# A change to a kernel

A Trainium2 kernel in raw Bass. Each change is traced through the code before it is run; then its result is given, and at the end why.

## The inputs

From the reference program:

~~~python
kernel_name = 'mk_seq_preln_d1_jaxref_r4_00af31'
~~~

The reference program's inputs, by name, type and shape:

~~~text
L0_attn_x: float32 [4, 2048, 256]
L0_attn_Wq: float32 [256, 256]
L0_attn_bq: float32 [256]
L0_attn_Wk: float32 [256, 256]
L0_attn_bk: float32 [256]
L0_attn_Wv: float32 [256, 256]
L0_attn_bv: float32 [256]
L0_attn_Wo: float32 [256, 256]
L0_attn_bo: float32 [256]
L0_ffn_W_r: float32 [256, 256]
L0_ffn_W_k: float32 [256, 256]
L0_ffn_W_v: float32 [256, 256]
L0_ffn_mu_r: float32 [256]
L0_ffn_mu_k: float32 [256]
~~~

## The kernel

This version passes the check below. Parts that the changes do not touch are left out, as marked.

~~~python
from contextlib import ExitStack
import concourse.bass as bass
from concourse import mybir
F32 = mybir.dt.float32
BF16 = mybir.dt.bfloat16
I32 = mybir.dt.int32
ALU = mybir.AluOpType
ACT = mybir.ActivationFunctionType
AX = mybir.AxisListType
P = 128
B, N, C, H = 4, 2048, 256, 16
D = C // H
KH = C // P
TB = 512
TT = TB // P
BLOCKS = B * N // TB
BPB = N // TB
G = 4
UNITS = B * H // G
QB = N // TB
ITS = UNITS * QB
CH = N // P
KB = N // TB
PARTS = 3
PAIRS = ((0, 0), (1, 0), (2, 0), (0, 1), (1, 1), (0, 2))
SR = len(PAIRS) * D
MR = SR + PARTS
QRING = 4
SCALE = float(D) ** 0.5
EPS = 1e-5
RSQRT_SEED = float(0x5F3759DF)
DMA = 16
class Steps:
    CREDIT = 2
    def __init__(self, sem, names):
        self.sem, self.names = sem, names
    def start(self, eng):
        eng.sem_inc(self.sem, self.CREDIT * len(self.names))
    def done(self, ins):
        ins.then_inc(self.sem, 1)
    def done_alone(self, eng):
        eng.sem_inc(self.sem, 1)
    def value(self, block, name):
        return (block + self.CREDIT) * len(self.names) + self.names.index(name) + 1
    def wait(self, eng, block, name):
        eng.wait_ge(self.sem, self.value(block, name))
LN_STEPS = ([f"stats{t}" for t in range(TT)] + ["all stats"] + [f"meanvar{t}" for t in range(TT)] +
            ["eps", "shift", "seed"] + [f"newton{n}{s}" for n in range(3) for s in "abc"] +
            [f"norm{t}" for t in range(TT)])
def settle(eng, sem):
    eng.sem_inc(sem, 1)
# ... lines 52 to 65 left out
    last = "seed"
# ... lines 67 to 70 left out
        steps.done(dve.scalar_tensor_tensor(out=z, in0=t, scalar=-0.5, in1=ve, op0=ALU.mult, op1=ALU.mult))
        steps.wait(dve, blk, f"newton{n}b")
        steps.done(dve.scalar_tensor_tensor(out=y, in0=z, scalar=1.5, in1=y, op0=ALU.add, op1=ALU.mult))
        last = f"newton{n}c"
# ... lines 75 to 83 left out
def stage_project(nc, psum, x, wqT, wkT, wvT, bq, bk, q_d, k_d, v_d):
    with ExitStack() as ctx:
        def sb(name, shape, dt):
            return ctx.enter_context(nc.sbuf_tensor(name, shape, dt))
        def sem(name):
            return ctx.enter_context(nc.semaphore(name))
        ident = sb("p_ident", [P, P], F32)
# ... lines 91 to 114 left out
        PER_SLOT = 4 + 4
        x_v = x.rearrange("b (m t p) c -> (b m) p t c", p=P, t=TT)
        block = ctx.enter_context(nc.Block())
# ... lines 118 to 153 left out
        def _(pool):
            make_identity(pool, ident, s_id)
        @block.vector
        def _(dve):
            ln.start(dve)
            spl.start(dve)
            def norm(blk, s, turn):
                dve.wait_ge(s_x[s], DMA * (turn + 1))
                layernorm(dve, ln, blk, x_sb[s], xn[s], stats, mv, work)
            def pair(turn, last):
                for s in range(2):
                    blk = turn * 2 + s
                    if not (last and s):
                        norm(blk + 1, 1 - s, turn + s)
                    for j, (n, h) in enumerate(jobs):
                        av.wait(dve, blk, f"part0_{n}{h}")
                        spl.done(dve.tensor_tensor(rest[s][:, j, :], full[s][:, j, :],
                                                   parts[s][:, j, 0, :], ALU.subtract))
                        spl.wait(dve, blk, f"rest_{n}{h}")
                        spl.done(dve.tensor_copy(parts[s][:, j, 1, :], rest[s][:, j, :]))
                        spl.wait(dve, blk, f"part1_{n}{h}")
                        spl.done(dve.tensor_tensor(parts[s][:, j, 2, :], rest[s][:, j, :],
                                                   parts[s][:, j, 1, :], ALU.subtract))
            norm(0, 0, 0)
            with dve.Fori(0, BLOCKS // 2 - 1) as turn:
                pair(turn, False)
            pair(BLOCKS // 2 - 1, True)
# ... lines 181 to 186 left out
            def turned(blk, s):
                ln.wait(te, blk, f"norm{TT - 1}")
                for h in range(KH):
                    for t in range(TT):
                        m = te.transpose(psum[:, h, t * P:(t + 1) * P], xn[s][:, t, h * P:(h + 1) * P],
                                         ident[:, :])
                    pt.done(m)
# ... lines 194 to 221 left out
            def keep_turned(blk, s):
                for h in range(KH):
                    pt.wait(ac, blk, f"turned{h}")
                    act.done(ac.copy(xnT[s][:, h, :], psum[:, h, :]))
# ... lines 226 to 245 left out
def stage_attend(nc, psum, q_d, k_d, v_d, num_d, den_d):
    LEAD = CH + 4
    AHEAD = LEAD - CH
    ST, O, SP, TR = 0, 4, 5, 7
    with ExitStack() as ctx:
        def sb(name, shape, dt):
            return ctx.enter_context(nc.sbuf_tensor(name, shape, dt))
        def sem(name):
            return ctx.enter_context(nc.semaphore(name))
        ks = sb("a_ks", [MR, 2, G, N], BF16)
        qs = sb("a_qs", [MR, QRING, G * TB], BF16)
# ... lines 257 to 260 left out
        ident = sb("a_ident", [P, P], BF16)
        mx = sb("a_mx", [P, G * TT, KB], F32)
        m = sb("a_m", [P, G * TT], F32)
        m_rest = sb("a_mrest", [P, G * TT], F32)
        m_parts = sb("a_mparts", [P, PARTS, G * TT], BF16)
        m_rows = sb("a_mrows", [PARTS * G * TT, P], BF16)
# ... lines 267 to 274 left out
        s_sp = sem("a_s_sp")
        s_mx = sem("a_s_mx")
        s_ch = sem("a_s_ch")
        s_mt = sem("a_s_mt")
        s_mc = sem("a_s_mc")
        s_mr = sem("a_s_mr")
        s_pv = sem("a_s_pv")
        s_oe = sem("a_s_oe")
        s_out = sem("a_s_out")
        s_te, s_sp_gate = sem("a_s_te"), sem("a_s_gate")
        K_INC, Q_INC, V_INC = DMA * len(PAIRS), DMA * len(PAIRS), DMA
        M_INC, OUT_INC = DMA * PARTS, DMA * 2 * G
        CHAIN = 5
        block = ctx.enter_context(nc.Block())
        @block.sync
        def _(sp):
            def load_k(piece):
                dst = ks[:, (piece // G) % 2, piece % G, :]
                for r, (_, a) in enumerate(PAIRS):
                    sp.dma_start(dst[r * D:(r + 1) * D, :],
                                 k_d[piece // H, (piece // (H // KH)) % KH, a,
                                     bass.ds((piece % (H // KH)) * D, D), :]).then_inc(s_k, DMA)
# ... lines 297 to 305 left out
                sp.dma_start(v_in[:, (piece // G) % 2, bass.ds(c, CH // G), :],
                             v_d[piece // G, :, bass.ds(c, CH // G), :]).then_inc(s_v, DMA)
            def rows(it):
                sp.wait_ge(s_mc, it + 1)
                settle(sp, s_sp_gate)
                for a in range(PARTS):
                    sp.dma_start(qs[SR + a:SR + a + 1, it % QRING, :].rearrange("o (n p) -> o n p", p=P),
                                 m_rows[a * G * TT:(a + 1) * G * TT, :]).then_inc(s_mr, DMA)
# ... lines 314 to 321 left out
            def body(it, k, q):
                sp.wait_ge(s_st, it * 2 * CH + 1)
                sp.wait_ge(s_vc, it * CH + CH)
                settle(sp, s_sp_gate)
                if k:
                    load_k(it + G)
                    load_v(it + G)
                else:
                    sp.sem_inc(s_k, K_INC)
                    sp.sem_inc(s_v, V_INC)
                if q:
                    load_q(it + QRING - 1)
                else:
                    sp.sem_inc(s_q, Q_INC)
                if not isinstance(it, int) or it + 1 < ITS:
                    rows(it + 1)
                sp.wait_ge(s_k, K_INC * (it + G + 1))
                settle(sp, s_sp_gate)
                sp.wait_ge(s_v, V_INC * (it + G + 1))
                settle(sp, s_sp_gate)
                sp.wait_ge(s_q, Q_INC * (it + QRING))
                settle(sp, s_sp_gate)
                out(it)
            sp.sem_inc(s_out, DMA)
            for n in range(G):
                load_k(n)
                if n < QRING - 1:
                    load_q(n)
# ... lines 350 to 359 left out
        def _(pool):
            make_identity(pool, ident, s_id)
            pool.wait_ge(s_id, 2)
            pool.memset(v_st[:, :, :, :], 0.0).then_inc(s_one, 1)
            pool.wait_ge(s_one, 1)
            pool.memset(v_st[:, :, :, D:D + 1], 1.0).then_inc(s_one, 1)
            for u in range(2):
                pool.wait_ge(s_one, 2 + u)
                pool.memset(ks[SR:MR, u, :, :], 1.0).then_inc(s_one, 1)
            pool.wait_ge(s_one, 4)
            def copy_v(it, c):
                pool.tensor_copy(v_st[:, c, :, 0:D],
                                 v_in[:, (it // QB) % 2, c, :].rearrange("p (g d) -> p g d", g=G)
                                 ).then_inc(s_vc, 1)
            pool.wait_ge(s_v, V_INC * G)
            for c in range(CH):
                copy_v(0, c)
            with pool.Fori(0, ITS - 1) as it:
                for c in range(CH):
                    if c in (0, CH - CH // G):
                        pool.wait_ge(s_v, V_INC * (it + G + (c > 0)))
                    pool.wait_ge(s_pv, it * CH + c + 3)
                    copy_v(it + 1, c)
        @block.scalar
        def _(ac):
            ac.sem_inc(s_exp, 2)
            ac.sem_inc(s_oe, 1)
            with ac.Fori(0, ITS) as it:
                for c in range(CH):
                    ac.wait_ge(s_pv, it * CH + c + 1)
                    for half in range(2):
                        ac.wait_ge(s_st, it * 2 * CH + 2 * c + half + 1)
                        ac.activation(p_sb[:, c % 2, 2 * half:2 * half + 2, :],
                                      psum[:, ST + 2 * half:ST + 2 * half + 2, :], ACT.Exp,
                                      scale=SCALE).then_inc(s_exp, 1)
                ac.wait_ge(s_pv, it * CH + CH + 2)
                ac.wait_ge(s_out, it * OUT_INC + DMA)
                ac.copy(o_sb[:, :], psum[:, O, :]).then_inc(s_oe, 1)
        def stream(it, c):
            late = c >= CH - AHEAD
            return it + 1 + late, (c + AHEAD) % CH, (LEAD + CH * it + c) * KB
        @block.vector
        def _(dve):
            def reduce(pair, tile):
                for kb in range(KB):
                    dve.wait_ge(s_sp, tile + kb + 1)
                    dve.tensor_reduce(mx[:, pair, kb:kb + 1], psum[:, SP + kb % 2, :], AX.X, ALU.max
                                      ).then_inc(s_mx, 1)
            def chain(blk, tiles):
                dve.wait_ge(s_mx, tiles)
                dve.tensor_reduce(m[:, :], mx[:, :, :], AX.X, ALU.max).then_inc(s_ch, 1)
                dve.wait_ge(s_ch, blk * CHAIN + 1)
                dve.wait_ge(s_mt, blk) if not isinstance(blk, int) or blk else None
                dve.tensor_scalar(m_parts[:, 0, :], m[:, :], -1.0, None, ALU.mult).then_inc(s_ch, 1)
                dve.wait_ge(s_ch, blk * CHAIN + 2)
                dve.scalar_tensor_tensor(out=m_rest[:, :], in0=m[:, :], scalar=-1.0, in1=m_parts[:, 0, :],
                                         op0=ALU.mult, op1=ALU.subtract).then_inc(s_ch, 1)
                dve.wait_ge(s_ch, blk * CHAIN + 3)
                dve.tensor_copy(m_parts[:, 1, :], m_rest[:, :]).then_inc(s_ch, 1)
                dve.wait_ge(s_ch, blk * CHAIN + 4)
                dve.tensor_tensor(m_parts[:, 2, :], m_rest[:, :], m_parts[:, 1, :], ALU.subtract
                                  ).then_inc(s_ch, 1)
            def keep_rows(blk):
                dve.wait_ge(s_mt, blk + 1)
                dve.wait_ge(s_mr, M_INC * blk) if not isinstance(blk, int) or blk else None
                dve.tensor_copy(m_rows[:, :], psum[0:PARTS * G * TT, TR, 0:P // 2].bitcast(BF16)
                                ).then_inc(s_mc, 1)
            def body(it, steps):
                for c in steps:
                    blk, pair, tile = stream(it, c)
                    reduce(pair, tile)
                    if pair == CH - 1:
                        chain(blk, tile + KB)
                    if pair == 1 and c:
                        keep_rows(it + 1)
            for pair in range(CH):
                reduce(pair, pair * KB)
            chain(0, CH * KB)
            keep_rows(0)
            for pair in range(AHEAD):
                reduce(pair, (CH + pair) * KB)
            with dve.Fori(0, ITS - 2) as it:
                body(it, range(CH))
            body(ITS - 2, range(CH - AHEAD))
            keep_rows(ITS - 1)
        @block.tensor
        def _(te):
            def scores(it, c, half):
                te.wait_ge(s_exp, it * 2 * CH + 2 * c + half + 1)
                for g in range(2 * half, 2 * half + 2):
                    mm = te.matmul(psum[:, ST + g, :], ks[0:MR, (it // QB) % 2, g, c * P:(c + 1) * P],
                                   qs[0:MR, it % QRING, g * TB:(g + 1) * TB], start=True, stop=True)
                mm.then_inc(s_st, 1)
            def peak(blk, pair, tile, kbs):
                for kb in kbs:
                    te.wait_ge(s_mx, tile + kb - 1) if not isinstance(tile, int) or tile + kb > 1 else None
                    te.matmul(psum[:, SP + kb % 2, :], qs[0:SR, blk % QRING, pair * P:(pair + 1) * P],
                              ks[0:SR, (blk // QB) % 2, pair // TT, kb * TB:(kb + 1) * TB],
                              start=True, stop=True).then_inc(s_sp, 1)
            def turn(blk):
                te.wait_ge(s_ch, CHAIN * (blk + 1))
                te.wait_ge(s_mc, blk) if not isinstance(blk, int) or blk else None
                settle(te, s_te)
                te.transpose(psum[0:PARTS * G * TT, TR, 0:P // 2].bitcast(BF16),
                             m_parts[:, :, :].rearrange("p a n -> p (a n)"), ident[:, :]).then_inc(s_mt, 1)
            def times_v(it, c):
                te.wait_ge(s_exp, it * 2 * CH + 2 * c + 4)
                te.wait_ge(s_vc, it * CH + c + 1)
                if c == 0:
                    te.wait_ge(s_oe, it + 1)
                for g in range(G):
                    mm = te.matmul(psum[32 * g:32 * g + 32, O, :], v_st[:, c, g, :],
                                   p_sb[:, c % 2, g, :], start=(c == 0), stop=(c == CH - 1))
                mm.then_inc(s_pv, 1)
            def body(it, steps):
                te.wait_ge(s_mr, M_INC * (it + 1))
                for c in range(CH):
                    blk, pair, tile = stream(it, c)
                    ahead = c < steps
                    if ahead and c == 0:
                        te.wait_ge(s_k, K_INC * (it + G))
                    if ahead and pair == 3 * TT:
                        te.wait_ge(s_k, K_INC * (it + G + 1))
                    if ahead and pair == 0:
                        te.wait_ge(s_q, Q_INC * (it + 3))
                    scores(it, c, 0)
                    if ahead:
                        peak(blk, pair, tile, (0,))
                    scores(it, c, 1)
                    if ahead:
                        peak(blk, pair, tile, (1,))
                    if c:
                        times_v(it, c - 1)
                    if ahead:
                        peak(blk, pair, tile, (2, 3))
                    if steps and c == CH - AHEAD:
                        turn(it + 1)
                times_v(it, CH - 1)
            te.sem_inc(s_pv, 2)
            te.wait_ge(s_id, 2)
            te.wait_ge(s_q, Q_INC)
            for n in range(G):
                te.wait_ge(s_k, K_INC * (n + 1))
                for pair in range(TT * n, TT * n + TT):
                    peak(0, pair, pair * KB, range(KB))
            te.wait_ge(s_one, 4)
            te.wait_ge(s_q, Q_INC * (QRING - 1))
            turn(0)
            for pair in range(AHEAD):
                peak(1, pair, (CH + pair) * KB, range(KB))
            with te.Fori(0, ITS - 2) as it:
                body(it, CH)
            body(ITS - 2, CH - AHEAD)
            body(ITS - 1, 0)
def stage_invert(nc, den_d, rden_d):
    W = H * B * N // P
    with ExitStack() as ctx:
        d = ctx.enter_context(nc.sbuf_tensor("i_den", [P, W], F32))
        r = ctx.enter_context(nc.sbuf_tensor("i_rden", [P, W], F32))
        s_in, s_r, s_o = (ctx.enter_context(nc.semaphore(f"i_s_{n}")) for n in ("in", "r", "out"))
        block = ctx.enter_context(nc.Block())
        @block.sync
        def _(sp):
            sp.dma_start(d[:, :], den_d.rearrange("h (a w) -> (h a) w", w=W)).then_inc(s_in, DMA)
            sp.wait_ge(s_r, 1)
            sp.dma_start(rden_d.rearrange("h (a w) -> (h a) w", w=W), r[:, :]).then_inc(s_o, DMA)
            sp.wait_ge(s_o, DMA)
        @block.vector
        def _(dve):
            dve.wait_ge(s_in, DMA)
            dve.reciprocal(r[:, :], d[:, :]).then_inc(s_r, 1)
def stage_mix(nc, psum, x, num_d, rden_d, bv, woT, bo, wrT, wkT, wvT, mu_r, mu_k, out):
    with ExitStack() as ctx:
        def sb(name, shape, dt):
            return ctx.enter_context(nc.sbuf_tensor(name, shape, dt))
        def sem(name):
            return ctx.enter_context(nc.semaphore(name))
        def two(name, shape):
            return [sb(f"m_{name}{s}", shape, F32) for s in range(2)]
        ident = sb("m_ident", [P, P], F32)
        w_sb = {n: sb(f"m_w{n}", [P, KH, C], F32) for n in "orkv"}
        col = {n: sb(f"m_{n}", [P, KH], F32) for n in ("bv", "mr", "mk")}
        bo_sb = sb("m_bo", [P, C], F32)
        x_sb, x1 = two("x", [P, TT, C]), two("x1", [P, TT, C])
        num, rden, hT = two("num", [P, KH, TB]), two("rden", [P, KH, TB]), two("hT", [P, KH, TB])
        xn = sb("m_xn", [P, TT, C], F32)
        xT = two("xT", [P, KH, TB + 1])
        diff = sb("m_diff", [P, KH, TB], F32)
        xr, xk = two("xr", [P, KH, TB]), two("xk", [P, KH, TB])
        kr, ka = sb("m_kr", [P, KH, TB], F32), sb("m_ka", [P, KH, TB], F32)
        gate = two("gate", [P, TT, C])
        y = two("y", [P, TT, C])
        stats = sb("m_stats", [P, TT, 6], F32)
        mv = sb("m_mv", [P, TT, 2], F32)
        work = sb("m_work", [P, 5, TT], F32)
        s_w, s_id, s_gate = sem("m_s_w"), sem("m_s_id"), sem("m_s_gate")
        s_in = [sem(f"m_s_in{s}") for s in range(2)]
        s_out = [sem(f"m_s_out{s}") for s in range(2)]
        HH = H // KH
        N_IN = (HH + 2) * KH
        ln = Steps(sem("m_s_ln"), ["x1"] + LN_STEPS)
        pf = Steps(sem("m_s_pf"), ["proj", "turned0", "turned1"])
        pb_ = Steps(sem("m_s_pb"), ["k", "r", "v"])
        gf = Steps(sem("m_s_gf"), ["h0", "h1", "xb"])
        gb = Steps(sem("m_s_gb"), ["sq", "y"])
        af = Steps(sem("m_s_af"), ["bias0", "bias1", "xT0", "xT1"])
        ab = Steps(sem("m_s_ab"), ["relu", "gate"])
        vb = Steps(sem("m_s_vb"), ["prev", "diff", "xk0", "xk1", "xr0", "xr1"])
        vy = Steps(sem("m_s_vy"), ["gated"])
        NW = 4 + 3 + 1
        x_v = x.rearrange("b (m t p) c -> (b m) p t c", p=P, t=TT)
        out_v = out.rearrange("b (m t p) c -> (b m) p t c", p=P, t=TT)
        block = ctx.enter_context(nc.Block())
        def turns(eng, front, back):
            def one(first, last):
                for n in range(BPB):
                    if not (last and n == BPB - 1):
                        front(first + n + 1, n + 1)
                    back(first + n, n)
            front(0, 0)
            with eng.Fori(0, B - 1) as seq:
                one(seq * BPB, False)
            one((B - 1) * BPB, True)
        def uses(blk):
            return blk // 2
        @block.sync
        def _(sp):
            for n, src in (("o", woT), ("r", wrT), ("k", wkT), ("v", wvT)):
                sp.dma_start(w_sb[n][:, :, :], src.rearrange("(k p) n -> p k n", p=P)).then_inc(s_w, DMA)
            for n, src in (("bv", bv), ("mr", mu_r), ("mk", mu_k)):
                sp.dma_start(col[n][:, :], src).then_inc(s_w, DMA)
            sp.dma_start(bo_sb[:, :], bo.rearrange("(o c) -> o c", o=1).to_broadcast([P, C])
                         ).then_inc(s_w, DMA)
            def front(blk, n):
                s = n % 2
                gf.wait(sp, blk - 2, "xb")
                ln.wait(sp, blk - 2, "x1")
                settle(sp, s_gate)
                tok = bass.ds(blk * TB, TB)
                for k in range(KH):
                    sp.dma_start(num[s][:, k, :], num_d[k * P:(k + 1) * P, tok]).then_inc(s_in[s], DMA)
                    for h in range(HH):
                        sp.dma_start(rden[s][h * D:(h + 1) * D, k, :],
                                     rden_d[k * HH + h:k * HH + h + 1, tok].to_broadcast([D, TB])
                                     ).then_inc(s_in[s], DMA)
                    sp.dma_start(x_sb[s][:, 2 * k:2 * k + 2, :], x_v[blk, :, 2 * k:2 * k + 2, :]
                                 ).then_inc(s_in[s], DMA)
            def back(blk, n):
                gb.wait(sp, blk, "y")
                settle(sp, s_gate)
                sp.dma_start(out_v[blk, :, :, :], y[n % 2][:, :, :]).then_inc(s_out[n % 2], DMA)
            for s in range(2):
                sp.sem_inc(s_out[s], DMA)
            def ahead(blk, n):
                if not (isinstance(blk, int) and blk + 2 >= BLOCKS):
                    front(blk + 2, n)
                back(blk, n)
            front(0, 0)
            front(1, 1)
            with sp.Fori(0, B - 1) as seq:
                for n in range(BPB):
                    ahead(seq * BPB + n, n)
            for n in range(BPB):
                ahead((B - 1) * BPB + n, n)
            for s in range(2):
                sp.wait_ge(s_out[s], DMA * (BLOCKS // 2 + 1))
        @block.gpsimd
        def _(pool):
            gf.start(pool)
            gb.start(pool)
            make_identity(pool, ident, s_id)
            pool.wait_ge(s_w, DMA * NW)
            def front(blk, n):
                s = n % 2
                pool.wait_ge(s_in[s], DMA * N_IN * (uses(blk) + 1))
                for k in range(KH):
                    pf.wait(pool, blk - 2, "proj")
                    gf.done(pool.tensor_tensor(hT[s][:, k, :], num[s][:, k, :], rden[s][:, k, :], ALU.mult))
                gf.done(pool.tensor_tensor(x_sb[s][:, :, :], x_sb[s][:, :, :],
                                           bo_sb[:, :].unsqueeze(1).to_broadcast([P, TT, C]), ALU.add))
            def back(blk, n):
                s = n % 2
                ab.wait(pool, blk, "relu")
                pb_.wait(pool, blk - 1, "v")
                gb.done(pool.tensor_tensor(ka[:, :, :], kr[:, :, :], kr[:, :, :], ALU.mult))
                vy.wait(pool, blk, "gated")
                gb.done(pool.tensor_tensor(y[s][:, :, :], y[s][:, :, :], x1[s][:, :, :], ALU.add))
            turns(pool, front, back)
        @block.scalar
        def _(ac):
            af.start(ac)
            ab.start(ac)
            ac.wait_ge(s_w, DMA * NW)
            def front(blk, n):
                s = n % 2
                for k in range(KH):
                    gf.wait(ac, blk, f"h{k}")
                    af.done(ac.activation(hT[s][:, k, :], hT[s][:, k, :], ACT.Identity,
                                          bias=col["bv"][:, k:k + 1]))
                for k in range(KH):
                    pf.wait(ac, blk, f"turned{k}")
                    vb.wait(ac, blk - 1, "prev")
                    af.done(ac.copy(xT[s][:, k, 1:TB + 1], psum[:, 2 + k, :]))
            def back(blk, n):
                s = n % 2
                pb_.wait(ac, blk, "k")
                gb.wait(ac, blk - 1, "sq")
                ab.done(ac.activation(kr[:, :, :], psum[:, 4:6, :], ACT.Relu))
                pb_.wait(ac, blk, "r")
                vy.wait(ac, blk - 2, "gated")
                ab.done(ac.activation(gate[s][:, :, :].rearrange("p t c -> p (t c)"),
                                      psum[:, 6:8, :].rearrange("p a c -> p (a c)"), ACT.Sigmoid))
            turns(ac, front, back)
        @block.vector
        def _(dve):
            for steps in (ln, vb, vy):
                steps.start(dve)
            dve.wait_ge(s_w, DMA * NW)
            def front(blk, n):
                s = n % 2
                pf.wait(dve, blk, "proj")
                gf.wait(dve, blk, "xb")
                gb.wait(dve, blk - 2, "y")
                ln.done(dve.tensor_tensor(x1[s][:, :, :].rearrange("p t c -> p (t c)"),
                                          psum[:, 0:2, :].rearrange("p a c -> p (a c)"),
                                          x_sb[s][:, :, :].rearrange("p t c -> p (t c)"), ALU.add))
                ln.wait(dve, blk, "x1")
                pf.wait(dve, blk - 1, "turned1")
                layernorm(dve, ln, blk, x1[s], xn, stats, mv, work)
                af.wait(dve, blk, "xT1")
                if n % BPB == 0:
                    vb.done(dve.memset(xT[s][:, :, 0:1], 0.0))
                else:
                    vb.done(dve.tensor_copy(xT[s][:, :, 0:1], xT[1 - s][:, :, TB:TB + 1]))
                vb.wait(dve, blk, "prev")
                vb.done(dve.tensor_tensor(diff[:, :, :], xT[s][:, :, 1:TB + 1], xT[s][:, :, 0:TB],
                                          ALU.subtract))
                vb.wait(dve, blk, "diff")
                pb_.wait(dve, blk - 2, "r")
                for name, dst, mu in (("xk", xk, "mk"), ("xr", xr, "mr")):
                    for k in range(KH):
                        vb.done(dve.scalar_tensor_tensor(out=dst[s][:, k, :], in0=diff[:, k, :],
                                                         scalar=col[mu][:, k:k + 1], in1=xT[s][:, k, 0:TB],
                                                         op0=ALU.mult, op1=ALU.add))
            def back(blk, n):
                s = n % 2
                pb_.wait(dve, blk, "v")
                ab.wait(dve, blk, "gate")
                dve.wait_ge(s_out[s], DMA * (uses(blk) + 1))
                vy.done(dve.tensor_tensor(y[s][:, :, :].rearrange("p t c -> p (t c)"),
                                          psum[:, 4:6, :].rearrange("p a c -> p (a c)"),
                                          gate[s][:, :, :].rearrange("p t c -> p (t c)"), ALU.mult))
            turns(dve, front, back)
        @block.tensor
        def _(te):
            pf.start(te)
            pb_.start(te)
            te.wait_ge(s_w, DMA * NW)
            te.wait_ge(s_id, 2)
            def by_token(bank, lhsT, w, steps):
                for t in range(TT):
                    for k in range(KH):
                        mm = te.matmul(psum[:, bank + t // 2, (t % 2) * C:(t % 2 + 1) * C],
                                       lhsT[:, k, t * P:(t + 1) * P], w[:, k, :],
                                       start=(k == 0), stop=(k == KH - 1))
                steps.done(mm)
            def proj(blk, n):
                af.wait(te, blk, "bias1")
                ln.wait(te, blk - 1, "x1")
                by_token(0, hT[n % 2], w_sb["o"], pf)
            def turned(blk, n):
                ln.wait(te, blk, f"norm{TT - 1}")
                af.wait(te, blk - 1, "xT1")
                for h in range(KH):
                    for t in range(TT):
                        mm = te.transpose(psum[:, 2 + h, t * P:(t + 1) * P], xn[:, t, h * P:(h + 1) * P],
                                          ident[:, :])
                    pf.done(mm)
            def products(blk, n):
                s = n % 2
                vb.wait(te, blk, "xk1")
                vy.wait(te, blk - 1, "gated")
                for h in range(KH):
                    for k in range(KH):
                        mm = te.matmul(psum[:, 4 + h, :], w_sb["k"][:, k, h * P:(h + 1) * P], xk[s][:, k, :],
                                       start=(k == 0), stop=(k == KH - 1))
                pb_.done(mm)
                vb.wait(te, blk, "xr1")
                ab.wait(te, blk - 1, "gate")
                by_token(6, xr[s], w_sb["r"], pb_)
            def value(blk, n):
                gb.wait(te, blk, "sq")
                by_token(4, ka, w_sb["v"], pb_)
            pending = []
            def front(blk, n):
                proj(blk, n)
                if isinstance(blk, int) and blk == 0:
                    turned(blk, n)
                else:
                    pending.append((blk, n))
            def back(blk, n):
                products(blk, n)
                if pending:
                    turned(*pending.pop())
                value(blk, n)
            turns(te, front, back)
def build(nc, a):
    dram = nc.dram_tensor
    q_d = dram("q_parts", (BLOCKS, KH, PARTS, P, TB), BF16).ap()
    k_d = dram("k_parts", (B, KH, PARTS, P, N), BF16).ap()
    v_d = dram("v_rows", (UNITS, P, CH, G * D), F32).ap()
    num_d = dram("numerators", (C, B * N), F32).ap()
    den_d = dram("denominators", (H, B * N), F32).ap()
    rden_d = dram("inverse_denominators", (H, B * N), F32).ap()
    with nc.psum_tensor("psum", [P, 8, TB], F32) as psum:
        stage_project(nc, psum, a["x"], a["wqT"], a["wkT"], a["wvT"], a["bq"], a["bk"], q_d, k_d, v_d)
        stage_attend(nc, psum, q_d, k_d, v_d, num_d, den_d)
        stage_invert(nc, den_d, rden_d)
        stage_mix(nc, psum, a["x"], num_d, rden_d, a["bv"], a["woT"], a["bo"], a["fwrT"], a["fwkT"],
                  a["fwvT"], a["mu_r"], a["mu_k"], a["out"])
def kernel(L0_attn_x, L0_attn_Wq, L0_attn_bq, L0_attn_Wk, L0_attn_bk, L0_attn_Wv, L0_attn_bv,
           L0_attn_Wo, L0_attn_bo, L0_ffn_W_r, L0_ffn_W_k, L0_ffn_W_v, L0_ffn_mu_r, L0_ffn_mu_k):
# ... lines 782 to 784 left out
    turned = {"wqT": L0_attn_Wq, "wkT": L0_attn_Wk, "wvT": L0_attn_Wv, "woT": L0_attn_Wo,
              "fwrT": L0_ffn_W_r, "fwkT": L0_ffn_W_k, "fwvT": L0_ffn_W_v}
# ... lines 787 to 789 left out
    arrays.update(x=np.asarray(L0_attn_x), bo=np.asarray(L0_attn_bo))
    nc = bacc.Bacc("TRN2", target_bir_lowering=False, num_devices=1)
    a = {n: nc.dram_tensor(n, w.shape, mybir.dt.from_np(w.dtype), kind="ExternalInput").ap()
         for n, w in arrays.items()}
    a["out"] = nc.dram_tensor("out", (B, N, C), F32, kind="ExternalOutput").ap()
# ... lines 795 to 797 left out
~~~

## The check

Each version is built for the chip and then run in the instruction-level simulator with its race detector on. The run must end, and the outputs must be finite and agree with the reference within bounds. A version can fail by a data race, a semaphore race, a deadlock, NaN or inf, wrong values, a read of memory that it has not written, or a refusal by the build. The simulator fills memory that was never written with NaN and refuses most reads of bytes that still belong to an earlier tile. The race detector takes semaphore waits and drains, with what follows from them, as order. Queue order serves between TensorE's matmuls and transposes, except in the row-tile case below; on another engine it does not order a compute instruction's write after an earlier compute instruction's read, whatever the distance. It also counts as data races, when nothing orders them, two engines on one PSUM bank and 32-partition quadrant, reads included; two matmuls from different row tiles of one tiling mode into one bank and quadrant; and two Pool instructions in which different Q7 cores both read or both write the same 16 partitions, the cores being counted from each operand's start partition. A wait on an engine's compute instruction covers its earlier compute instructions. Most reads of SBUF or PSUM bytes last written under another tensor's name are refused, padding included.

## Change 1, to the kernel above

~~~diff
--- before.py
+++ after.py
@@ -246,7 +246,10 @@
 def stage_attend(nc, psum, q_d, k_d, v_d, num_d, den_d):
     LEAD = CH + 4
     AHEAD = LEAD - CH
-    ST, O, SP, TR = 0, 4, 5, 7
+    ST, O, RING = 0, 4, 5
+    NRING, TURN_AT = 3, CH - AHEAD + 1
+    SLOTS = CH * KB + 2
+    FIRST = LEAD * KB + 2
     with ExitStack() as ctx:
         def sb(name, shape, dt):
             return ctx.enter_context(nc.sbuf_tensor(name, shape, dt))
@@ -275,8 +278,6 @@
         s_sp = sem("a_s_sp")
         s_mx = sem("a_s_mx")
         s_ch = sem("a_s_ch")
-        s_mt = sem("a_s_mt")
-        s_mc = sem("a_s_mc")
         s_mr = sem("a_s_mr")
         s_pv = sem("a_s_pv")
         s_oe = sem("a_s_oe")
@@ -285,6 +286,14 @@
         K_INC, Q_INC, V_INC = DMA * len(PAIRS), DMA * len(PAIRS), DMA
         M_INC, OUT_INC = DMA * PARTS, DMA * 2 * G
         CHAIN = 5
+        def stream(it, c):
+            late = c >= CH - AHEAD
+            return it + 1 + late, (c + AHEAD) % CH, c * KB + 2 * (c > TURN_AT)
+        def slot(it, n):
+            return FIRST + SLOTS * it + n, RING + (FIRST + n) % NRING
+        TURN = (TURN_AT + 1) * KB
+        SKIPPED = TURN - (CH - AHEAD) * KB
+        BEFORE = range(-AHEAD, CH)
         block = ctx.enter_context(nc.Block())
         @block.sync
         def _(sp):
@@ -306,7 +315,7 @@
                 sp.dma_start(v_in[:, (piece // G) % 2, bass.ds(c, CH // G), :],
                              v_d[piece // G, :, bass.ds(c, CH // G), :]).then_inc(s_v, DMA)
             def rows(it):
-                sp.wait_ge(s_mc, it + 1)
+                sp.wait_ge(s_mx, NRING + slot(it - 1, TURN)[0] + 2)
                 settle(sp, s_sp_gate)
                 for a in range(PARTS):
                     sp.dma_start(qs[SR + a:SR + a + 1, it % QRING, :].rearrange("o (n p) -> o n p", p=P),
@@ -343,6 +352,7 @@
                 settle(sp, s_sp_gate)
                 out(it)
             sp.sem_inc(s_out, DMA)
+            sp.sem_inc(s_mr, DMA)
             for n in range(G):
                 load_k(n)
                 if n < QRING - 1:
@@ -395,21 +405,18 @@
                 ac.wait_ge(s_pv, it * CH + CH + 2)
                 ac.wait_ge(s_out, it * OUT_INC + DMA)
                 ac.copy(o_sb[:, :], psum[:, O, :]).then_inc(s_oe, 1)
-        def stream(it, c):
-            late = c >= CH - AHEAD
-            return it + 1 + late, (c + AHEAD) % CH, (LEAD + CH * it + c) * KB
         @block.vector
         def _(dve):
-            def reduce(pair, tile):
+            def reduce(it, pair, first):
                 for kb in range(KB):
-                    dve.wait_ge(s_sp, tile + kb + 1)
-                    dve.tensor_reduce(mx[:, pair, kb:kb + 1], psum[:, SP + kb % 2, :], AX.X, ALU.max
+                    n, bank = slot(it, first + kb)
+                    dve.wait_ge(s_sp, n + 1)
+                    dve.tensor_reduce(mx[:, pair, kb:kb + 1], psum[:, bank, :], AX.X, ALU.max
                                       ).then_inc(s_mx, 1)
-            def chain(blk, tiles):
-                dve.wait_ge(s_mx, tiles)
+            def chain(it, blk, first):
+                dve.wait_ge(s_mx, NRING + slot(it, first + KB)[0])
                 dve.tensor_reduce(m[:, :], mx[:, :, :], AX.X, ALU.max).then_inc(s_ch, 1)
                 dve.wait_ge(s_ch, blk * CHAIN + 1)
-                dve.wait_ge(s_mt, blk) if not isinstance(blk, int) or blk else None
                 dve.tensor_scalar(m_parts[:, 0, :], m[:, :], -1.0, None, ALU.mult).then_inc(s_ch, 1)
                 dve.wait_ge(s_ch, blk * CHAIN + 2)
                 dve.scalar_tensor_tensor(out=m_rest[:, :], in0=m[:, :], scalar=-1.0, in1=m_parts[:, 0, :],
@@ -419,29 +426,26 @@
                 dve.wait_ge(s_ch, blk * CHAIN + 4)
                 dve.tensor_tensor(m_parts[:, 2, :], m_rest[:, :], m_parts[:, 1, :], ALU.subtract
                                   ).then_inc(s_ch, 1)
-            def keep_rows(blk):
-                dve.wait_ge(s_mt, blk + 1)
-                dve.wait_ge(s_mr, M_INC * blk) if not isinstance(blk, int) or blk else None
-                dve.tensor_copy(m_rows[:, :], psum[0:PARTS * G * TT, TR, 0:P // 2].bitcast(BF16)
-                                ).then_inc(s_mc, 1)
+            def keep_rows(it):
+                n, bank = slot(it, TURN)
+                dve.wait_ge(s_sp, n + 2)
+                dve.wait_ge(s_mr, M_INC * (it + 1) + DMA)
+                dve.tensor_copy(m_rows[:, :], psum[0:PARTS * G * TT, bank, 0:P // 2].bitcast(BF16)
+                                ).then_inc(s_mx, 2)
             def body(it, steps):
                 for c in steps:
-                    blk, pair, tile = stream(it, c)
-                    reduce(pair, tile)
+                    blk, pair, first = stream(it, c)
+                    reduce(it, pair, first)
                     if pair == CH - 1:
-                        chain(blk, tile + KB)
-                    if pair == 1 and c:
-                        keep_rows(it + 1)
-            for pair in range(CH):
-                reduce(pair, pair * KB)
-            chain(0, CH * KB)
-            keep_rows(0)
-            for pair in range(AHEAD):
-                reduce(pair, (CH + pair) * KB)
+                        chain(it, blk, first)
+                    if c == TURN_AT:
+                        keep_rows(it)
+            body(-1, BEFORE)
             with dve.Fori(0, ITS - 2) as it:
                 body(it, range(CH))
             body(ITS - 2, range(CH - AHEAD))
-            keep_rows(ITS - 1)
+            dve.sem_inc(s_mx, SKIPPED)
+            keep_rows(ITS - 2)
         @block.tensor
         def _(te):
             def scores(it, c, half):
@@ -450,18 +454,21 @@
                     mm = te.matmul(psum[:, ST + g, :], ks[0:MR, (it // QB) % 2, g, c * P:(c + 1) * P],
                                    qs[0:MR, it % QRING, g * TB:(g + 1) * TB], start=True, stop=True)
                 mm.then_inc(s_st, 1)
-            def peak(blk, pair, tile, kbs):
+            def peak(it, c, kbs):
+                blk, pair, first = stream(it, c)
                 for kb in kbs:
-                    te.wait_ge(s_mx, tile + kb - 1) if not isinstance(tile, int) or tile + kb > 1 else None
-                    te.matmul(psum[:, SP + kb % 2, :], qs[0:SR, blk % QRING, pair * P:(pair + 1) * P],
+                    n, bank = slot(it, first + kb)
+                    te.wait_ge(s_mx, n + 1)
+                    te.matmul(psum[:, bank, :], qs[0:SR, blk % QRING, pair * P:(pair + 1) * P],
                               ks[0:SR, (blk // QB) % 2, pair // TT, kb * TB:(kb + 1) * TB],
                               start=True, stop=True).then_inc(s_sp, 1)
-            def turn(blk):
-                te.wait_ge(s_ch, CHAIN * (blk + 1))
-                te.wait_ge(s_mc, blk) if not isinstance(blk, int) or blk else None
+            def turn(it):
+                n, bank = slot(it, TURN)
+                te.wait_ge(s_ch, CHAIN * (it + 2))
+                te.wait_ge(s_mx, n + 1)
                 settle(te, s_te)
-                te.transpose(psum[0:PARTS * G * TT, TR, 0:P // 2].bitcast(BF16),
-                             m_parts[:, :, :].rearrange("p a n -> p (a n)"), ident[:, :]).then_inc(s_mt, 1)
+                te.transpose(psum[0:PARTS * G * TT, bank, 0:P // 2].bitcast(BF16),
+                             m_parts[:, :, :].rearrange("p a n -> p (a n)"), ident[:, :]).then_inc(s_sp, 2)
             def times_v(it, c):
                 te.wait_ge(s_exp, it * 2 * CH + 2 * c + 4)
                 te.wait_ge(s_vc, it * CH + c + 1)
@@ -472,9 +479,9 @@
                                    p_sb[:, c % 2, g, :], start=(c == 0), stop=(c == CH - 1))
                 mm.then_inc(s_pv, 1)
             def body(it, steps):
-                te.wait_ge(s_mr, M_INC * (it + 1))
+                te.wait_ge(s_mr, M_INC * (it + 1) + DMA)
                 for c in range(CH):
-                    blk, pair, tile = stream(it, c)
+                    blk, pair, _ = stream(it, c)
                     ahead = c < steps
                     if ahead and c == 0:
                         te.wait_ge(s_k, K_INC * (it + G))
@@ -484,51 +491,38 @@
                         te.wait_ge(s_q, Q_INC * (it + 3))
                     scores(it, c, 0)
                     if ahead:
-                        peak(blk, pair, tile, (0,))
+                        peak(it, c, (0,))
                     scores(it, c, 1)
                     if ahead:
-                        peak(blk, pair, tile, (1,))
+                        peak(it, c, (1,))
                     if c:
                         times_v(it, c - 1)
                     if ahead:
-                        peak(blk, pair, tile, (2, 3))
-                    if steps and c == CH - AHEAD:
-                        turn(it + 1)
+                        peak(it, c, (2, 3))
+                    if c == steps and steps:
+                        te.sem_inc(s_sp, SKIPPED)
+                    if c == TURN_AT and steps:
+                        turn(it)
                 times_v(it, CH - 1)
             te.sem_inc(s_pv, 2)
+            te.sem_inc(s_mx, NRING)
             te.wait_ge(s_id, 2)
             te.wait_ge(s_q, Q_INC)
             for n in range(G):
                 te.wait_ge(s_k, K_INC * (n + 1))
                 for pair in range(TT * n, TT * n + TT):
-                    peak(0, pair, pair * KB, range(KB))
+                    peak(-1, pair - AHEAD, range(KB))
             te.wait_ge(s_one, 4)
             te.wait_ge(s_q, Q_INC * (QRING - 1))
-            turn(0)
-            for pair in range(AHEAD):
-                peak(1, pair, (CH + pair) * KB, range(KB))
+            for c in range(CH - AHEAD, CH):
+                peak(-1, c, range(KB))
+                if c == TURN_AT:
+                    turn(-1)
             with te.Fori(0, ITS - 2) as it:
                 body(it, CH)
             body(ITS - 2, CH - AHEAD)
             body(ITS - 1, 0)
-def stage_invert(nc, den_d, rden_d):
-    W = H * B * N // P
-    with ExitStack() as ctx:
-        d = ctx.enter_context(nc.sbuf_tensor("i_den", [P, W], F32))
-        r = ctx.enter_context(nc.sbuf_tensor("i_rden", [P, W], F32))
-        s_in, s_r, s_o = (ctx.enter_context(nc.semaphore(f"i_s_{n}")) for n in ("in", "r", "out"))
-        block = ctx.enter_context(nc.Block())
-        @block.sync
-        def _(sp):
-            sp.dma_start(d[:, :], den_d.rearrange("h (a w) -> (h a) w", w=W)).then_inc(s_in, DMA)
-            sp.wait_ge(s_r, 1)
-            sp.dma_start(rden_d.rearrange("h (a w) -> (h a) w", w=W), r[:, :]).then_inc(s_o, DMA)
-            sp.wait_ge(s_o, DMA)
-        @block.vector
-        def _(dve):
-            dve.wait_ge(s_in, DMA)
-            dve.reciprocal(r[:, :], d[:, :]).then_inc(s_r, 1)
-def stage_mix(nc, psum, x, num_d, rden_d, bv, woT, bo, wrT, wkT, wvT, mu_r, mu_k, out):
+def stage_mix(nc, psum, x, num_d, den_d, rden_d, bv, woT, bo, wrT, wkT, wvT, mu_r, mu_k, out):
     with ExitStack() as ctx:
         def sb(name, shape, dt):
             return ctx.enter_context(nc.sbuf_tensor(name, shape, dt))
@@ -549,20 +543,25 @@
         kr, ka = sb("m_kr", [P, KH, TB], F32), sb("m_ka", [P, KH, TB], F32)
         gate = two("gate", [P, TT, C])
         y = two("y", [P, TT, C])
+        W = H * B * N // P
+        den, inv = sb("m_den", [P, W], F32), sb("m_inv", [P, W], F32)
         stats = sb("m_stats", [P, TT, 6], F32)
         mv = sb("m_mv", [P, TT, 2], F32)
         work = sb("m_work", [P, 5, TT], F32)
         s_w, s_id, s_gate = sem("m_s_w"), sem("m_s_id"), sem("m_s_gate")
+        s_den, s_inv, s_rden = sem("m_s_den"), sem("m_s_inv"), sem("m_s_rden")
         s_in = [sem(f"m_s_in{s}") for s in range(2)]
         s_out = [sem(f"m_s_out{s}") for s in range(2)]
         HH = H // KH
         N_IN = (HH + 2) * KH
         ln = Steps(sem("m_s_ln"), ["x1"] + LN_STEPS)
-        pf = Steps(sem("m_s_pf"), ["proj", "turned0", "turned1"])
+        pf = Steps(sem("m_s_pf"), ["proj"])
+        pf_t = Steps(sem("m_s_pt"), ["turned0", "turned1"])
         pb_ = Steps(sem("m_s_pb"), ["k", "r", "v"])
         gf = Steps(sem("m_s_gf"), ["h0", "h1", "xb"])
         gb = Steps(sem("m_s_gb"), ["sq", "y"])
-        af = Steps(sem("m_s_af"), ["bias0", "bias1", "xT0", "xT1"])
+        af = Steps(sem("m_s_af"), ["bias0", "bias1"])
+        at = Steps(sem("m_s_at"), ["xT0", "xT1"])
         ab = Steps(sem("m_s_ab"), ["relu", "gate"])
         vb = Steps(sem("m_s_vb"), ["prev", "diff", "xk0", "xk1", "xr0", "xr1"])
         vy = Steps(sem("m_s_vy"), ["gated"])
@@ -570,20 +569,20 @@
         x_v = x.rearrange("b (m t p) c -> (b m) p t c", p=P, t=TT)
         out_v = out.rearrange("b (m t p) c -> (b m) p t c", p=P, t=TT)
         block = ctx.enter_context(nc.Block())
-        def turns(eng, front, back):
-            def one(first, last):
+        def turns(eng, turn):
+            with eng.Fori(0, B - 1) as seq:
                 for n in range(BPB):
-                    if not (last and n == BPB - 1):
-                        front(first + n + 1, n + 1)
-                    back(first + n, n)
-            front(0, 0)
-            with eng.Fori(0, B - 1) as seq:
-                one(seq * BPB, False)
-            one((B - 1) * BPB, True)
+                    turn(seq * BPB + n, n)
+            for n in range(BPB):
+                turn((B - 1) * BPB + n, n)
+        def there(blk):
+            return not isinstance(blk, int) or blk < BLOCKS
         def uses(blk):
             return blk // 2
         @block.sync
         def _(sp):
+            flat = "h (a w) -> (h a) w"
+            sp.dma_start(den[:, :], den_d.rearrange(flat, w=W)).then_inc(s_den, DMA)
             for n, src in (("o", woT), ("r", wrT), ("k", wkT), ("v", wvT)):
                 sp.dma_start(w_sb[n][:, :, :], src.rearrange("(k p) n -> p k n", p=P)).then_inc(s_w, DMA)
             for n, src in (("bv", bv), ("mr", mu_r), ("mk", mu_k)):
@@ -610,17 +609,16 @@
                 sp.dma_start(out_v[blk, :, :, :], y[n % 2][:, :, :]).then_inc(s_out[n % 2], DMA)
             for s in range(2):
                 sp.sem_inc(s_out[s], DMA)
-            def ahead(blk, n):
-                if not (isinstance(blk, int) and blk + 2 >= BLOCKS):
-                    front(blk + 2, n)
+            def turn(blk, n):
+                if there(blk + 3):
+                    front(blk + 3, n + 3)
                 back(blk, n)
-            front(0, 0)
-            front(1, 1)
-            with sp.Fori(0, B - 1) as seq:
-                for n in range(BPB):
-                    ahead(seq * BPB + n, n)
-            for n in range(BPB):
-                ahead((B - 1) * BPB + n, n)
+            sp.wait_ge(s_inv, 1)
+            sp.dma_start(rden_d.rearrange(flat, w=W), inv[:, :]).then_inc(s_rden, DMA)
+            sp.wait_ge(s_rden, DMA)
+            for n in range(3):
+                front(n, n)
+            turns(sp, turn)
             for s in range(2):
                 sp.wait_ge(s_out[s], DMA * (BLOCKS // 2 + 1))
         @block.gpsimd
@@ -637,30 +635,34 @@
                     gf.done(pool.tensor_tensor(hT[s][:, k, :], num[s][:, k, :], rden[s][:, k, :], ALU.mult))
                 gf.done(pool.tensor_tensor(x_sb[s][:, :, :], x_sb[s][:, :, :],
                                            bo_sb[:, :].unsqueeze(1).to_broadcast([P, TT, C]), ALU.add))
-            def back(blk, n):
+            def turn(blk, n):
                 s = n % 2
                 ab.wait(pool, blk, "relu")
                 pb_.wait(pool, blk - 1, "v")
                 gb.done(pool.tensor_tensor(ka[:, :, :], kr[:, :, :], kr[:, :, :], ALU.mult))
+                if there(blk + 2):
+                    front(blk + 2, n + 2)
                 vy.wait(pool, blk, "gated")
                 gb.done(pool.tensor_tensor(y[s][:, :, :], y[s][:, :, :], x1[s][:, :, :], ALU.add))
-            turns(pool, front, back)
+            for n in range(2):
+                front(n, n)
+            turns(pool, turn)
         @block.scalar
         def _(ac):
-            af.start(ac)
-            ab.start(ac)
+            for steps in (af, at, ab):
+                steps.start(ac)
             ac.wait_ge(s_w, DMA * NW)
-            def front(blk, n):
-                s = n % 2
+            def add_bias(blk, n):
                 for k in range(KH):
                     gf.wait(ac, blk, f"h{k}")
-                    af.done(ac.activation(hT[s][:, k, :], hT[s][:, k, :], ACT.Identity,
+                    af.done(ac.activation(hT[n % 2][:, k, :], hT[n % 2][:, k, :], ACT.Identity,
                                           bias=col["bv"][:, k:k + 1]))
+            def keep_turned(blk, n):
                 for k in range(KH):
-                    pf.wait(ac, blk, f"turned{k}")
+                    pf_t.wait(ac, blk, f"turned{k}")
                     vb.wait(ac, blk - 1, "prev")
-                    af.done(ac.copy(xT[s][:, k, 1:TB + 1], psum[:, 2 + k, :]))
-            def back(blk, n):
+                    at.done(ac.copy(xT[n % 2][:, k, 1:TB + 1], psum[:, 2 + k, :]))
+            def turn(blk, n):
                 s = n % 2
                 pb_.wait(ac, blk, "k")
                 gb.wait(ac, blk - 1, "sq")
@@ -669,11 +671,20 @@
                 vy.wait(ac, blk - 2, "gated")
                 ab.done(ac.activation(gate[s][:, :, :].rearrange("p t c -> p (t c)"),
                                       psum[:, 6:8, :].rearrange("p a c -> p (a c)"), ACT.Sigmoid))
-            turns(ac, front, back)
+                if there(blk + 1):
+                    keep_turned(blk + 1, n + 1)
+                if there(blk + 2):
+                    add_bias(blk + 2, n + 2)
+            add_bias(0, 0)
+            keep_turned(0, 0)
+            add_bias(1, 1)
+            turns(ac, turn)
         @block.vector
         def _(dve):
             for steps in (ln, vb, vy):
                 steps.start(dve)
+            dve.wait_ge(s_den, DMA)
+            dve.reciprocal(inv[:, :], den[:, :]).then_inc(s_inv, 1)
             dve.wait_ge(s_w, DMA * NW)
             def front(blk, n):
                 s = n % 2
@@ -684,9 +695,9 @@
                                           psum[:, 0:2, :].rearrange("p a c -> p (a c)"),
                                           x_sb[s][:, :, :].rearrange("p t c -> p (t c)"), ALU.add))
                 ln.wait(dve, blk, "x1")
-                pf.wait(dve, blk - 1, "turned1")
+                pf_t.wait(dve, blk - 1, "turned1")
                 layernorm(dve, ln, blk, x1[s], xn, stats, mv, work)
-                af.wait(dve, blk, "xT1")
+                at.wait(dve, blk, "xT1")
                 if n % BPB == 0:
                     vb.done(dve.memset(xT[s][:, :, 0:1], 0.0))
                 else:
@@ -709,11 +720,16 @@
                 vy.done(dve.tensor_tensor(y[s][:, :, :].rearrange("p t c -> p (t c)"),
                                           psum[:, 4:6, :].rearrange("p a c -> p (a c)"),
                                           gate[s][:, :, :].rearrange("p t c -> p (t c)"), ALU.mult))
-            turns(dve, front, back)
+            def turn(blk, n):
+                if there(blk + 1):
+                    front(blk + 1, n + 1)
+                back(blk, n)
+            front(0, 0)
+            turns(dve, turn)
         @block.tensor
         def _(te):
-            pf.start(te)
-            pb_.start(te)
+            for steps in (pf, pf_t, pb_):
+                steps.start(te)
             te.wait_ge(s_w, DMA * NW)
             te.wait_ge(s_id, 2)
             def by_token(bank, lhsT, w, steps):
@@ -729,12 +745,12 @@
                 by_token(0, hT[n % 2], w_sb["o"], pf)
             def turned(blk, n):
                 ln.wait(te, blk, f"norm{TT - 1}")
-                af.wait(te, blk - 1, "xT1")
+                at.wait(te, blk - 1, "xT1")
                 for h in range(KH):
                     for t in range(TT):
                         mm = te.transpose(psum[:, 2 + h, t * P:(t + 1) * P], xn[:, t, h * P:(h + 1) * P],
                                           ident[:, :])
-                    pf.done(mm)
+                    pf_t.done(mm)
             def products(blk, n):
                 s = n % 2
                 vb.wait(te, blk, "xk1")
@@ -750,19 +766,16 @@
             def value(blk, n):
                 gb.wait(te, blk, "sq")
                 by_token(4, ka, w_sb["v"], pb_)
-            pending = []
-            def front(blk, n):
-                proj(blk, n)
-                if isinstance(blk, int) and blk == 0:
-                    turned(blk, n)
-                else:
-                    pending.append((blk, n))
-            def back(blk, n):
+            def turn(blk, n):
+                if there(blk + 1):
+                    proj(blk + 1, n + 1)
                 products(blk, n)
-                if pending:
-                    turned(*pending.pop())
+                if there(blk + 1):
+                    turned(blk + 1, n + 1)
                 value(blk, n)
-            turns(te, front, back)
+            proj(0, 0)
+            turned(0, 0)
+            turns(te, turn)
 def build(nc, a):
     dram = nc.dram_tensor
     q_d = dram("q_parts", (BLOCKS, KH, PARTS, P, TB), BF16).ap()
@@ -774,8 +787,7 @@
     with nc.psum_tensor("psum", [P, 8, TB], F32) as psum:
         stage_project(nc, psum, a["x"], a["wqT"], a["wkT"], a["wvT"], a["bq"], a["bk"], q_d, k_d, v_d)
         stage_attend(nc, psum, q_d, k_d, v_d, num_d, den_d)
-        stage_invert(nc, den_d, rden_d)
-        stage_mix(nc, psum, a["x"], num_d, rden_d, a["bv"], a["woT"], a["bo"], a["fwrT"], a["fwkT"],
+        stage_mix(nc, psum, a["x"], num_d, den_d, rden_d, a["bv"], a["woT"], a["bo"], a["fwrT"], a["fwkT"],
                   a["fwvT"], a["mu_r"], a["mu_k"], a["out"])
 def kernel(L0_attn_x, L0_attn_Wq, L0_attn_bq, L0_attn_Wk, L0_attn_bk, L0_attn_Wv, L0_attn_bv,
            L0_attn_Wo, L0_attn_bo, L0_ffn_W_r, L0_ffn_W_k, L0_ffn_W_v, L0_ffn_mu_r, L0_ffn_mu_k):
~~~

### Trace

1. The hunks, in order.
- Constants: `SP` and `TR` go; PSUM banks 5 to 7 become a ring (`RING`, `NRING`).
- `s_mt` and `s_mc` are removed.
- `stream` moves; `slot`, `TURN`, `SKIPPED`, `BEFORE` are new.
- `rows` waits on `s_mx`; SP credits `s_mr` with 16.
- DVE `reduce`, `chain`, `keep_rows` and the prologue use slots; `dve.sem_inc(s_mx, SKIPPED)` is added.
- PE `peak` and `turn` use slots; `te.sem_inc(s_mx, NRING)` and `te.sem_inc(s_sp, SKIPPED)` are added.
- `stage_invert` goes; `den`, `inv`, `s_den`, `s_inv`, `s_rden` enter `stage_mix`.
- `pf` splits into `pf` and `pf_t`, `af` into `af` and `at`.
- `turns` is rewritten: SP loads three blocks ahead; Pool `front` and ACT `add_bias` run two ahead.
- `build` passes `den_d`.

2. Numbers. CH=16, KB=4, AHEAD=4, ITS=64, TURN_AT=13, SLOTS=66, FIRST=82, TURN=56, SKIPPED=56−48=8. `slot(-1, -16)` is 82−66−16=0, in bank 5+66%3=5. Since 66%3=0, the bank is 5 + slot%3 on every trip. Within a trip c=11 takes 44 to 47, c=13 takes 52 to 55, the turn takes 56 and 57, and c=14 starts at 58.

3. Can PE overwrite a ring bank that DVE still reads? `s_mx` starts at 3, so `te.wait_ge(s_mx, n + 1)` means slot n−3, the same bank, has been reduced.
- First trip: slot 3 waits for 4, the reduce of slot 0.
- Turn at slot 72 (bank 5): waits for 73, so slot 69 is done.
- Slot 74 (bank 7) waits for 75, slot 71.
- Slot 75 (bank 5) waits for 76. The count jumps 75→77 at the `keep_rows` copy, so that copy alone meets it.

The credit precedes PE's own first wait for 1, and every DVE increment follows an `s_sp` wait on a later matmul. The ring holds.

4. The waits removed with `s_mt` and `s_mc`.
- `turn(it)` waits for `s_ch` ≥ 5(it+2), the last step of `chain` for blk=it+1.
- The next `chain` rewrites `m_parts`, but `keep_rows(it)` stands before it on DVE with `dve.wait_ge(s_sp, n + 2)`, which the transpose meets.
- `rows(0)` waits for 3+72+2=77, exactly the value after the copy.
- `keep_rows(-1)` waits for `s_mr` ≥ 16, the SP credit. `keep_rows(0)` waits for 64, the credit plus all three DMAs of `rows(0)`, the same value as PE `body(0)`.

The Trainium skill, "DMA: Bandwidth & Descriptors", wants a DMA semaphore at 0 at first use. `s_mr` now starts at 16. The waits still fall on full totals, so this is a small open risk. The rest of the SP prologue, `load_q` and `out` are left out.

5. Last trip, DVE side. With it=62 the base is 82+66·62=4174. `chain` waits for `s_mx` ≥ 3+4174+48=4225, so every reduce has completed before `dve.sem_inc(s_mx, SKIPPED)` lifts the count to 4233. `turn(62)` waits for 4231, which only that increment can meet. Its bank last held slot 4221, already reduced. `rows(63)` waits for 4235, the copy. No increment is in flight here.

6. Last trip, PE side. `body(ITS - 2, CH - AHEAD)` has steps=12. At c=11 PE issues slots 4218 to 4221, each with `.then_inc(s_sp, 1)`. At c=12 it issues `scores(62,12,0)`, `scores(62,12,1)` and `times_v(62,11)`, then `te.sem_inc(s_sp, SKIPPED)`. Does a wait prove those peaks complete before the increment?
- `scores(62,12,1)` and `times_v(62,11)` wait for `s_exp` ≥ 62·32+26. With the credit of 2 that is the exp of c=11, half 1.
- That exp waited on `s_st` for `scores(62,11,1)`, issued after slot 4218 and before slot 4219.
- The exp's `s_pv` wait and the `s_vc` wait reach only earlier `times_v` groups.
- The wait before slot 4221 is `s_mx` ≥ 4222, the reduce of slot 4218.

Slots 4219, 4220 and 4221 are therefore covered by no wait. The Trainium skill, "PSUM — Partial Sum Buffer", states that a semaphore operation on the sequencer waits only for earlier instructions to be dispatched, so it can fire while a matmul is in flight. DVE's `dve.wait_ge(s_sp, n + 1)` for 4220, 4221 and 4222 can then be met either by the matmul's own increment or by the 8. The increment is unordered with three waits, and a reduce could read a bank that PE is writing.

7. Space and first reads in `stage_mix`. W=1024, so `den` and `inv` add 8 KiB to roughly 106 KiB per partition, far from the limit. The DMA fills all of `den` (16·8=128 rows). The reciprocal waits on `s_den`, the store on `s_inv`, and `sp.wait_ge(s_rden, DMA)` precedes the first `rden_d` load. The reciprocal is a legal SBUF-to-SBUF DVE instruction.

8. Buffer reuse in `stage_mix`.
- SP `front(2)` rewrites slot 0 after `gf.wait(sp, 0, "xb")` and `ln.wait(sp, 0, "x1")`, which cover the Pool and DVE readers.
- Pool `front(blk+2)` writes `hT[s]` after `pf.wait(pool, blk, "proj")`, and that projection followed `bias1`.
- ACT `keep_turned(blk+1)` writes `xT` after `vb.wait(ac, blk, "prev")`, which covers DVE's earlier reads.
- Banks 2 and 3 are guarded by `at.wait(te, blk - 1, "xT1")`, and `xn` by `pf_t.wait(dve, blk - 1, "turned1")`.
- Each split semaphore is started and is incremented in name order, once per block.
- The Pool neighbours `ka` and `hT` span 128 partitions from partition 0, so each core keeps its own 16.

`layernorm` is partly left out.

9. Is there a cycle in `stage_mix`? PE `proj(blk+1)` needs `bias1(blk+1)` from ACT turn blk−1. That needs Pool `front(blk+1)` in Pool turn blk−1, which needs the load issued in SP turn blk−2, after `x1(blk-1)` and the store of blk−3. Each link points to an earlier block. In the prologue the order is bias(0), proj(0), norm(0), turned(0), `keep_turned(0)`, bias(1), and it resolves. At the end `there` drops blocks 16 and up on every engine, and 8 stores per slot plus the credit give 144 = 16·9.

10. Weighing. No refusal by the build and no deadlock turned up, and the ring and the new schedule are closed by printed waits. The one fault is `te.sem_inc(s_sp, SKIPPED)` at trip 62, unordered with DVE's waits for slots 4219 to 4221. The missing order exists on every schedule and is met before `stage_mix` runs. A PSUM conflict on those banks would only follow from it. The version would pass if the detector ordered a `sem_inc` behind earlier matmuls of its queue. The expected result is a semaphore race on `a_s_sp`.

Verdict before the run: it fails with a semaphore race (chance of passing: 30 in 100).

### Result

The version failed with a semaphore race.

~~~text
SemaphoreRace: PE (I-4207) increments semaphore 121:a_s_sp from 4222 to 4230 and is not ordered after DVE (I-2546)'s wait for it >= 4220, which can be met by PE (I-4184) (incremented it to 4220) and also by this update: on hardware the wait may pass after either.
~~~

## Trying a fix

Step 6 already found this fault: PE I-4207 is `te.sem_inc(s_sp, SKIPPED)`, 4222 to 4230; PE I-4184 is slot 4219's matmul; DVE I-2546 waits for 4220. PE must first wait for `s_mx` ≥ 4225, the reduce of slot 4221, so DVE's waits precede the jump.

~~~diff
--- before.py
+++ after.py
@@ -501,4 +501,5 @@
                         peak(it, c, (2, 3))
                     if c == steps and steps:
+                        te.wait_ge(s_mx, NRING + slot(it, c * KB)[0])
                         te.sem_inc(s_sp, SKIPPED)
                     if c == TURN_AT and steps:
~~~

At c=12 the new wait is 3+4174+48=4225, so every reduce has passed its `s_sp` wait before PE adds 8. DVE's own jump on `s_mx` follows the `chain` wait for the same 4225, so it is ordered after the increments counted here. No deadlock: slots through 4221 were issued at c=11. The totals stay unchanged. The remaining risk is a fault in `stage_mix` or in left-out lines that this race hid. Chance of passing: 85 in 100.

The patched version passed the check.

The run confirms the patch and the forecast; the patched version was not run on a chip. It cures the fault: every DVE wait that the 8 could meet has passed before PE adds it. PE gives up its freedom to run past c=12 of trip 62 before slot 4221 is reduced. `te.sem_inc(s_sp, SKIPPED)` could instead follow `te.wait_ge(s_ch, CHAIN * (it + 2))` in `turn` on that trip (not run).

## Why change 1 failed

The deciding rule is this: an increment that a wait did not count, but that could meet it, must be ordered after that wait, or after the increments that the wait counted. Before change 1 the printed lines raise `s_sp` only on matmuls of one queue.

On a chip the 8 could land while slot 4219's matmul is in flight, and DVE could read that bank early, a bank collision by the page that step 6 names (not run).

The trace in hindsight. Step 6 decided it, and its list of slots 4219 to 4221 holds.

The result settles step 10's doubt: the detector does not order `sem_inc` behind earlier matmuls of its queue. Step 4's `s_mr` credit stands unchanged in the patched version, so the check accepts it; the chip is not settled. Step 4 rested partly on the left-out SP prologue, and step 8 on `layernorm`.

To carry over. Where a standalone `sem_inc` skips counts on a semaphore that other instructions also increment, list every wait that the jump could meet without being counted by it. Check that waits or drains order the `sem_inc` after each of those waits, or after the increments that the wait counts.
